# A change to a kernel

A Trainium2 kernel in raw Bass. Each change is traced through the code before it is run; then its result is given, and at the end why.

## The inputs

From the reference program:

~~~python
kernel_name = 'mk_lm_tower_d1_tok_ids512_r4_189e75'
~~~

The reference program's inputs, by name, type and shape:

~~~text
x: int32 [128, 128]
L0_tok_weight: float32 [12500, 128]
L0_tok_num_value: int32 [12500]
L0_tok_is_num: bool [12500]
L0_attn_Wq: float32 [128, 512]
L0_attn_Wkv: float32 [128, 1024]
L0_attn_scale: float32 [8]
L0_attn_mix_pre: float32 [8, 8]
L0_attn_mix_post: float32 [8, 8]
L0_attn_Wout: float32 [512, 128]
L0_attn_bout: float32 [128]
L0_ffn_Wr_sp: float32 [128, 8]
L0_ffn_br_sp: float32 [8]
L0_ffn_Wr_fq: float32 [128, 8]
L0_ffn_br_fq: float32 [8]
L0_ffn_Ws1: float32 [128, 512]
L0_ffn_bs1: float32 [512]
L0_ffn_Ws2: float32 [512, 128]
L0_ffn_bs2: float32 [128]
L0_ffn_W1_sp: float32 [8, 128, 512]
L0_ffn_b1_sp: float32 [8, 512]
L0_ffn_W2_sp: float32 [8, 512, 128]
L0_ffn_b2_sp: float32 [8, 128]
L0_ffn_W1_fq: float32 [8, 128, 512]
L0_ffn_b1_fq: float32 [8, 512]
L0_ffn_W2_fq: float32 [8, 512, 128]
L0_ffn_b2_fq: float32 [8, 128]
~~~

## The kernel

This version passes the check below. Parts that the changes do not touch are left out, as marked.

~~~python
from contextlib import ExitStack
import concourse.bass as bass
from concourse import mybir
F32 = mybir.dt.float32
F32R = mybir.dt.float32r
BF16 = mybir.dt.bfloat16
I32 = mybir.dt.int32
U8 = mybir.dt.uint8
ALU = mybir.AluOpType
ACT = mybir.ActivationFunctionType
X_AXIS = mybir.AxisListType.X
P = 128
VOCAB, D = 12500, 128
B, N = 128, 128
TILES = B * N // P
H, DH = 8, 64
HD = H * DH
HC = HD // P
E, FF = 8, 512
FC = FF // P
CAP = 1280
ROWS = E * CAP
BANKS = 2
RE = BANKS * E
# ... lines 25 to 31 left out
DROPPED = 1 << 20
# ... lines 33 to 35 left out
def need(eng, sem, count, most=None):
    if isinstance(count, int):
        if most is not None:
            count = min(count, most)
        if count <= 0:
            return
    eng.wait_ge(sem, count)
def need_apart(eng, sem, count):
    need(eng, sem, count)
    if not isinstance(count, int):
        eng.nop(nofuse=True)
class Chain:
    def __init__(self, eng, sem):
        self.eng, self.sem, self.n, self.at = eng, sem, 0, None
# ... lines 50 to 66 stand in the diff
        _, _, per, before = self.at
        assert self.n - before == per, (self.n - before, per)
        self.n = before + per * rounds
        self.at = None
def pipelined(eng, step, body, first, last, lead, end, chain=None, per=0):
# ... lines 72 to 82 left out
def build(nc, x, weight, num_value, is_num, Wq, Wkv, scale, mix_pre, mix_post, Wout, bout,
# ... lines 84 to 86 left out
    sent = [nc.dram_tensor(f"sent_{b}", (ROWS, D), F32).ap() for b in ("sp", "fq")]
    answered = [nc.dram_tensor(f"answered_{b}", (ROWS, D), F32).ap() for b in ("sp", "fq")]
    with ExitStack() as whole:
        def keep(name, shape, dt=F32):
            return whole.enter_context(nc.sbuf_tensor(name, shape, dt))
        ident = keep("ident", [P, P])
        h_sb = keep("h_sb", [P, TILES * D])
        ids = keep("ids", [P, B], I32)
        slots = keep("slots", [P, TILES * BANKS], I32)
        gates = keep("gates", [P, TILES * BANKS])
# ... lines 97 to 107 left out
        for which, weights in enumerate(((W1_sp, b1_sp, W2_sp, b2_sp), (W1_fq, b1_fq, W2_fq, b2_fq), (Ws1, bs1, Ws2, bs2))):
            feed_forward(nc, which, *weights, bs2, sent, answered, ident, h_sb, slots, gates, norm2, acc,
                         out.rearrange("b n d -> (b n) d"))
def setup(nc, x, weight, num_value, is_num, Wq, Wkv, scale, mix_pre, mix_post, Wout,
# ... lines 112 to 115 left out
    with ExitStack() as s:
        def sb(name, shape, dt=F32):
            return s.enter_context(nc.sbuf_tensor(name, shape, dt))
        def sem(name):
            return s.enter_context(nc.semaphore(name))
# ... lines 121 to 168 left out
        def _(sp):
# ... lines 170 to 187 left out
        def _(pool):
# ... lines 189 to 205 left out
        def _(act):
            for n, (ps, hi) in enumerate(((ps_m, "M_hi"), (ps_n, "N_hi"))):
                act.wait_ge(s_M, n + 1)
                nc.scalar.activation(mats[hi][:, :], ps[:, :], ACT.Copy).then_inc(s_hi, 1)
            with act.Fori(0, chunks // 2) as i:
                for k in range(2):
# ... lines 212 to 214 left out
                    act.dma_start(t_t[:, bass.ds(i * (2 * CH) + k * CH, CH)], rows[k][:, :]).then_inc(s_put[k], 16)
# ... lines 216 to 218 left out
        def _(pe):
# ... lines 220 to 231 left out
            nc.tensor.transpose(ps_c[:, 256:384], idx_f[:, :], ident[:, :]).then_inc(s_coefd, 1)
# ... lines 233 to 241 left out
        def _(dve):
# ... lines 243 to 245 left out
            nc.vector.tensor_scalar(spre[:, :], pre[:, :], sc[:, 0:1], None, ALU.mult).then_inc(s_coef, 1)
# ... lines 247 to 254 left out
            for w, (src, co) in enumerate(((wqT, cpre), (wo, cpost))):
                for c in range(HC):
                    nc.vector.tensor_tensor(mixed[w * HC + c][:, :, :], src[:, c, :].unsqueeze(1).to_broadcast([P, H, D]),
                                            co[:, c, :].unsqueeze(2).to_broadcast([P, H, D]), ALU.mult).then_inc(s_mixed, 1)
# ... lines 259 to 269 left out
            with dve.Fori(0, chunks // 2) as i:
                link.enter(i, 0, per)
                for k in range(2):
# ... lines 273 to 284 left out
                    need_apart(dve, s_sine, 2 * i + (k + 1))
                    nc.vector.copy_predicated(rows[k][:, :].rearrange("p (r d) -> p r d", r=VC),
                                              mask_c[k][:, :].unsqueeze(2).to_broadcast([VP, VC, D]),
                                              sines[k][:, :].rearrange("p (r d) -> p r d", r=VC)).then_inc(s_done, 1)
# ... lines 289 to 296 stand in the diff
        def pb(name, cols):
            return s.enter_context(nc.psum_tensor(name, [P, cols], F32))
        def sem(name):
            return s.enter_context(nc.semaphore(name))
        got = [sb(f"got{k}", [P, D]) for k in range(8)]
        gi = [sb(f"gi{k}", [P, 4], I32) for k in range(2)]
        x1 = [sb(f"x1_{k}", [P, 2 * D]) for k in range(2)]
        xT_hi = sb("xT_hi", [P, 4, 2 * N], F32R)
        xT_lo = sb("xT_lo", [P, 4, 2 * N], F32R)
# ... lines 306 to 308 left out
        expd = [sb(f"expd{k}", [P, H * N]) for k in range(2)]
        total = [sb(f"total{k}", [P, H]) for k in range(4)]
        rtotal = [sb(f"rtotal{k}", [P, H]) for k in range(2)]
        prob = [sb(f"prob{k}", [P, H * N]) for k in range(2)]
# ... lines 313 to 319 stand in the diff
        mv2 = [sb(f"mv2_{k}", [P, 4, 2]) for k in range(2)]
        var = sb("var", [P, 8])
        rstd = [sb(f"rstd{k}", [P, 8]) for k in range(2)]
        power = sb("power", [P, 8])
        wr = sb("wr", [P, RE])
        br_b = sb("br_b", [P, RE])
        tri = sb("tri", [P, P], BF16)
# ... lines 327 to 347 stand in the diff
        ps_x = pb("ps_x", 512)
        ps_o = pb("ps_o", 512)
        names = ("scored", "copied", "maxed", "expd", "rtot", "normed", "turned", "turn_out", "u_made", "u_out",
                 "pv", "h1", "w_made", "w_hi", "w_lo", "x_made", "x_turned", "xhi", "xlo", "stat1", "stat2",
                 "rstd", "x2", "x2_turned", "x2T", "logit", "logit_out", "chosen", "cum", "cum_out", "routed",
                 "gate_in", "gate_exp", "resid", "const", "cload", "chain", "pchain")
        S = {n: sem("a_" + n) for n in names}
        s_got = [sem(f"a_got{k}") for k in range(8)]
        s_sent = [sem(f"a_sent{k}") for k in range(8)]
        block = s.enter_context(nc.Block())
        def live(i, k):
            return not isinstance(i, int) or 0 <= BODY * i + k < TILES
        def tile(i, k):
            return i * BODY + k
        def group(i, k):
# ... lines 363 to 368 stand in the diff
            sp.dma_start(wr[:, E:RE], Wr_fq).then_inc(S["cload"], 16)
            sp.dma_start(br_b[:, 0:E], br_sp.rearrange("(o e) -> o e", o=1).to_broadcast([P, E])).then_inc(S["cload"], 16)
            sp.dma_start(br_b[:, E:RE], br_fq.rearrange("(o e) -> o e", o=1).to_broadcast([P, E])).then_inc(S["cload"], 16)
            sp.dma_start(bout_b[:, :], bout.rearrange("(o e) -> o e", o=1).to_broadcast([P, D])).then_inc(S["cload"], 16)
        @block.gpsimd
        def _(pool):
            link = Chain(pool, S["pchain"])
            link.inc(nc.gpsimd.memset(power[:, :], -0.5))
# ... lines 377 to 383 stand in the diff
            link(nc.gpsimd.affine_select(out=tri[:, :], in_=tri[:, :], compare_op=ALU.is_ge, fill=0.0,
                                         base=0, pattern=[[1, P]], channel_multiplier=-1))
            pool.wait_ge(S["cload"], 80)
            nc.gpsimd.memset(var[:, :], 1.0).then_inc(S["const"], 1)
# ... lines 388 to 399 stand in the diff
                    nc.gpsimd.indirect_dma_start(
# ... lines 401 to 415 stand in the diff
                    if live(i, k + 4):
                        need(pool, S["stat1"], quad(i, k + 4) + 1)
                    if live(i, k - 8):
                        need(pool, S["stat2"], quad(i, k - 8) + 1)
                    need(pool, S["x_made"], group(i, k), GROUPS)
                    need(pool, S["x2"], group(i, k - 12), GROUPS)
                    if not isinstance(i, int):
                        pool.nop(nofuse=True)
                    m1, m2 = mv1[(k // 4 + 1) % 2], mv2[(k // 4) % 2]
# ... lines 425 to 438 stand in the diff
        @block.tensor
        def _(pe):
            pe.wait_ge(S["const"], 1)
# ... lines 442 to 460 stand in the diff
                    need(pe, S["w_lo"], group(i, k) * 4 + 4)
                    cols = slice(b * N, (b + 1) * N)
                    hi, lo = xT_hi[:, m % 4, cols], xT_lo[:, m % 4, cols]
                    for n, (lhs, rhs) in enumerate(((hi, w_hi), (hi, w_lo), (lo, w_hi))):
                        r = rhs[m % 2][:, b, :, :].rearrange("p g j -> p (g j)")
                        for half in range(2):
                            mm = nc.tensor.matmul(ps_s[:, half * 512:(half + 1) * 512], lhs,
                                                  r[:, half * 512:(half + 1) * 512], start=(n == 0), stop=(n == 2))
                    mm.then_inc(S["scored"], 1)
                if live(i, k - 3):
                    need(pe, S["normed"], tile(i, k - 2))
                    need(pe, S["u_out"], tile(i, k - 3))
# ... lines 473 to 478 stand in the diff
                    for q in (2 * (k % 2), 2 * (k % 2) + 1):
                        need(pe, S["w_lo"], group(i, 2 * m) * 4 + q - 1)
                        for g in (2 * q, 2 * q + 1):
                            o = ps_w[q % 2][:, (g % 2) * 256:(g % 2 + 1) * 256]
# ... lines 483 to 485 left out
                            mm = nc.tensor.matmul(o, M_hi, xT_lo[:, m % 4, :], start=False, stop=True)
                        mm.then_inc(S["w_made"], 1)
                if live(i, k - 4):
                    need(pe, S["turn_out"], tile(i, k - 3))
                    need(pe, S["u_out"], tile(i, k - 3))
# ... lines 491 to 498 stand in the diff
                    mm.then_inc(S["pv"], 1)
                if live(i, k - 3):
                    m, b = (k - 3) // 2, (k - 3) % 2
                    need(pe, S["turn_out"], tile(i, k - 2))
                    cols = slice(b * N, (b + 1) * N)
                    hi, lo = xT_hi[:, m % 4, cols], xT_lo[:, m % 4, cols]
                    for n, (lhs, rhs) in enumerate(((hi, "N_hi"), (hi, "N_lo"), (lo, "N_hi"))):
                        for half in range(2):
# ... lines 507 to 520 stand in the diff
                    for b in range(4):
                        mm = nc.tensor.transpose(ps_x[:, b * N:(b + 1) * N], x2[(k - 10 + b) % 8][:, :], ident[:, :])
                    mm.then_inc(S["x2_turned"], 1)
            pipelined(pe, step, BODY, FIRST, LAST, LEAD, END)
        @block.scalar
        def _(act):
            def step(i, k):
                j = k % 4
                def exps(heads):
                    for g in heads:
                        ins = nc.scalar.activation(expd[(k - 1) % 2][:, g * N:(g + 1) * N],
                                                   masked[(k - 1) % 2][:, g * N:(g + 1) * N], ACT.Exp,
# ... lines 533 to 552 stand in the diff
                    exps(range(0, 3))
                if live(i, k - 3):
                    need(act, S["turned"], tile(i, k - 2))
                    need(act, S["pv"], tile(i, k - 4))
                    nc.scalar.activation(probT[(k - 3) % 2][:, :], ps_ut[:, :], ACT.Copy).then_inc(S["turn_out"], 1)
                if live(i, 2 * (k // 2 + 1)):
                    m = k // 2 + 1
                    for q in (2 * (k % 2), 2 * (k % 2) + 1):
                        need(act, S["w_made"], group(i, 2 * m) * 4 + q + 1)
                        need(act, S["scored"], tile(i, 2 * m) - 2)
# ... lines 563 to 572 stand in the diff
        def _(dve):
            link = Chain(dve, S["chain"])
            dve.wait_ge(S["const"], 1)
            link(nc.vector.tensor_copy(rank[:, :], rank_i[:, :]))
# ... lines 577 to 649 stand in the diff
                        need(dve, S["w_hi"], group(i, 2 * m) * 4 + q + 1)
# ... lines 651 to 667 stand in the diff
                        n2 = norm2[:, bass.ds(tile(i, k - 10) * 2, 8)].rearrange("p (t c) -> p t c", c=2)
# ... lines 669 to 704 stand in the diff
    routed = which < 2
    name = ("sp", "fq", "sh")[which]
    G = 2 * P
    EACH = ROWS // E // G if routed else B * N // G
    GROUPS = EACH * E if routed else EACH
    BODY, FIRST, LAST = (2 * EACH, 1, GROUPS // (2 * EACH) - 1) if routed else (4, 1, GROUPS // 4 - 1)
    RING = EACH if routed else 2
    LOADS = 64
    with ExitStack() as s:
        def sb(n, shape, dt=F32):
            return s.enter_context(nc.sbuf_tensor(f"{name}_{n}", shape, dt))
        def sem(n):
            return s.enter_context(nc.semaphore(f"{name}_{n}"))
# ... lines 718 to 724 left out
        xT_hi = [sb(f"xT_hi{k}", [P, G], F32R) for k in range(2)]
        xT_lo = [sb(f"xT_lo{k}", [P, G], F32R) for k in range(2)]
# ... lines 727 to 731 left out
        ps_x = [s.enter_context(nc.psum_tensor(f"{name}_ps_x{k}", [P, 512], F32)) for k in range(2)]
        ps_h = [s.enter_context(nc.psum_tensor(f"{name}_ps_h{k}", [P, FC, G], F32)) for k in range(2)]
        ps_o = [s.enter_context(nc.psum_tensor(f"{name}_ps_o{k}", [P, 512], F32)) for k in range(2)]
        S = {n: sem(n) for n in ("w_hi", "w_lo", "rows", "turned", "xhi", "xlo", "up", "gelu", "down", "part",
                                 "out", "added", "index")}
        s_w = [sem(f"w{k}") for k in range(2)]
        s_in = [sem(f"in{k}") for k in range(RING)] if routed else []
# ... lines 739 to 741 left out
        def live(i, k):
            return not isinstance(i, int) or 0 <= BODY * i + k < GROUPS
        def group(i, k):
            return i * BODY + k
# ... lines 746 to 754 left out
        def tile(i, t):
            return i * (BODY * TILES // GROUPS) + t
# ... lines 757 to 761 left out
        def _(sp):
            if which == 0:
                sp.dma_start(part[0][:, 0, :], bs2.rearrange("(o d) -> o d", o=1).to_broadcast([P, D])).then_inc(S["index"], 16)
            def step(i, k):
# ... lines 766 to 780 left out
                if routed and live(i, k + 4):
                    need(sp, S["turned"], group(i, k + 4) - RING + 1)
                    sp.dma_start(rows[(k + 4) % RING][:, :, :],
                                 dram_rows(sent[which], i, k + 4)).then_inc(s_in[(k + 4) % RING], 16)
# ... lines 785 to 792 left out
        def _(pe):
            def step(i, k):
                if live(i, k + 1):
# ... lines 796 to 801 left out
                    for b in range(2):
                        mm = nc.tensor.transpose(ps_x[c][:, b * P:(b + 1) * P], rows[(k + 1) % RING][:, b, :], ident[:, :])
                    mm.then_inc(S["turned"], 1)
                if live(i, k):
# ... lines 806 to 809 left out
                    for f in range(FC):
# ... lines 811 to 813 left out
                        mm = nc.tensor.matmul(ps_h[c][:, f, :], hi, xT_lo[c][:, :], start=False, stop=True)
                    mm.then_inc(S["up"], 1)
                if live(i, k - 1):
# ... lines 817 to 819 left out
                    for b in range(2):
                        for f in range(FC):
                            mm = nc.tensor.matmul(ps_o[c][:, b * D:(b + 1) * D], hid[c][:, f, b * P:(b + 1) * P],
# ... lines 823 to 826 left out
        def _(act):
            def step(i, k):
# ... lines 829 to 833 left out
                if live(i, k):
# ... lines 835 to 837 left out
                    for f in range(FC):
                        ins = nc.scalar.activation(hid[c][:, f, :], ps_h[c][:, f, :], ACT.Gelu, bias=b1_c[side(k)][:, f:f + 1])
# ... lines 840 to 842 left out
        def _(dve):
            def step(i, k):
                a = k + 2
                if opens(a) and live(i, a):
                    c = side(a)
                    e = expert(i, a)
                    dve.wait_ge(s_w[c], (i + a // EACH // 2 + 1) * LOADS if routed else LOADS)
# ... lines 850 to 852 left out
                    nc.vector.tensor_tensor(w1_lo[c][:, :], w1[c][:, :], w1_hi[c][:, :].bitcast(F32), ALU.subtract).then_inc(S["w_lo"], 1)
                if not routed and live(i, k + 2):
                    need(dve, S["turned"], group(i, k) + 1)
                    for b in range(2):
                        t = tile(i, 2 * (k + 2) + b)
                        ins = nc.vector.tensor_scalar(rows[k % 2][:, b, :], h_sb[:, bass.ds(t * D, D)],
                                                      norm2[:, bass.ds(t * 2, 1)], norm2[:, bass.ds(t * 2 + 1, 1)],
                                                      ALU.subtract, ALU.mult)
                    ins.then_inc(S["rows"], 1)
                if live(i, k + 1):
                    c = (k + 1) % 2
                    need(dve, S["xhi"], group(i, k) + 2)
                    nc.vector.tensor_tensor(xT_lo[c][:, :], ps_x[c][:, 0:G], xT_hi[c][:, :].bitcast(F32), ALU.subtract).then_inc(S["xlo"], 1)
                if which == 1 and live(i, k - 1):
                    for t in gathered(k - 1):
# ... lines 868 to 870 left out
                        nc.vector.scalar_tensor_tensor(a, back[t % 8][:, :], gates[:, bass.ds(n * 2, 1)], a,
                                                       ALU.mult, ALU.add).then_inc(S["added"], 1)
                if live(i, k - 1):
                    c = (k - 1) % 2
                    if which == 2:
                        need(dve, S["out"], group(i, k) - 2)
                        for b in range(2):
# ... lines 878 to 880 left out
                            ins = nc.vector.scalar_tensor_tensor(part[c][:, b, :], back[t % 8][:, :], gates[:, bass.ds(n * 2 + 1, 1)],
                                                                 acc[:, bass.ds(n * D, D)], ALU.mult, ALU.add)
                        ins.then_inc(S["part"], 1)
# ... lines 884 to 890 left out
                    nc.vector.tensor_tensor(res[c][:, :, :], ps_o[c][:, 0:G].rearrange("p (b d) -> p b d", b=2), plus,
                                            ALU.add).then_inc(S["out"], 1)
            pipelined(dve, step, BODY, FIRST, LAST, 4, GROUPS + 2)
        @block.gpsimd
        def _(pool):
            if which == 0:
                pool.wait_ge(S["index"], 16)
                per = TILES // 16
                with pool.Fori(0, 16) as i:
                    at = bass.ds(i * (per * D), per * D)
                    nc.gpsimd.tensor_tensor(acc[:, at].rearrange("p (t d) -> p t d", t=per),
                                            h_sb[:, at].rearrange("p (t d) -> p t d", t=per),
                                            part[0][:, 0, :].unsqueeze(1).to_broadcast([P, per, D]), ALU.add).then_inc(S["added"], 1)
# ... lines 904 to 906 left out
            def step(i, k):
# ... lines 908 to 916 left out
                nc.gpsimd.tensor_copy(back_i[c][:, 0:2 * len(ts)], slots[:, bass.ds(tile(i, ts[0]) * 2, 2 * len(ts))]).then_inc(S["index"], 1)
                need_apart(pool, S["index"], group(i, a) + 1)
                for n, t in enumerate(ts):
                    if which == 1:
                        need_apart(pool, S["added"], tile(i, t) - 7)
                    nc.gpsimd.indirect_dma_start(back[t % 8][:, :], None, answered[bank],
# ... lines 923 to 930 stand in the diff
        "L0_ffn_b1_sp", "L0_ffn_W2_sp", "L0_ffn_b2_sp", "L0_ffn_W1_fq", "L0_ffn_b1_fq", "L0_ffn_W2_fq", "L0_ffn_b2_fq"]
def kernel(**inputs):
    import numpy as np
# ... lines 934 to 945 left out
~~~

## The check

Each version is built for the chip and then run in the instruction-level simulator with its race detector on. The run must end, and the outputs must be finite and agree with the reference within bounds. A version can fail by a data race, a semaphore race, a deadlock, NaN or inf, wrong values, a read of memory that it has not written, or a refusal by the build. The simulator fills memory that was never written with NaN and refuses most reads of bytes that still belong to an earlier tile.

## Change 1, to the kernel above

~~~diff
--- before.py
+++ after.py
@@ -50,17 +50,17 @@
     def inc(self, ins):
         self.n += 1
         ins.then_inc(self.sem, 1)
-    def wait(self):
+    def wait(self, apart=False):
         if self.at is None:
             self.eng.wait_ge(self.sem, self.n)
         else:
             i, first, per, before = self.at
             self.eng.wait_ge(self.sem, i * per + (self.n - first * per))
-    def __call__(self, ins, apart=False):
+            if apart:
+                self.eng.nop(nofuse=True)
+    def __call__(self, ins):
         self.inc(ins)
         self.wait()
-        if apart and self.at is not None:
-            self.eng.nop(nofuse=True)
     def enter(self, i, first, per):
         self.at = (i, first, per, self.n)
     def leave(self, rounds):
@@ -289,8 +289,10 @@
                 link.leave(chunks // 2)
 def attention(nc, bout, Wr_sp, br_sp, Wr_fq, br_fq, table, sent, ident, h_sb, ids, slots, gates, norm2,
               mats, masked, off_diag):
-    BODY, FIRST, LAST, LEAD, END = 8, 3, 14, 12, TILES + 18
+    BODY, FIRST, LAST, LEAD, END = 16, 2, 7, 12, TILES + 21
     GROUPS, QUADS = TILES // 2, TILES // 4
+    BATCH = 8
+    LOGIT_COL, CUM_COL = D, D + BATCH * RE
     with ExitStack() as s:
         def sb(name, shape, dt=F32):
             return s.enter_context(nc.sbuf_tensor(name, shape, dt))
@@ -313,7 +315,7 @@
         probT = [sb(f"probT{k}", [P, H * N]) for k in range(2)]
         u = [sb(f"u{k}", [P, H * D]) for k in range(2)]
         bout_b = sb("bout_b", [P, D])
-        x2 = [sb(f"x2_{k}", [P, D]) for k in range(8)]
+        x2 = [sb(f"x2_{k}", [P, D]) for k in range(16)]
         x2T = sb("x2T", [P, 4 * N])
         stat = [sb(f"stat{k}", [P, 6]) for k in range(8)]
         mv1 = [sb(f"mv1_{k}", [P, 4, 2]) for k in range(2)]
@@ -327,21 +329,20 @@
         ones = sb("ones", [P, P], BF16)
         rank = sb("rank", [P, E])
         rank_i = sb("rank_i", [P, E], I32)
-        logits = sb("logits", [P, 4 * RE])
-        work = sb("work", [P, 4 * RE])
-        work2 = sb("work2", [P, 4 * RE])
-        expo = sb("expo", [P, 4 * RE])
-        chosen = sb("chosen", [P, 4 * RE], BF16)
-        counts = sb("counts", [P, 8 * RE])
-        before = sb("before", [P, 5 * RE])
-        top = sb("top", [P, 8])
-        gate = sb("gate", [P, 8])
-        key = sb("key", [P, 8])
-        place = sb("place", [P, 8])
-        slot = sb("slot", [P, 8])
-        over = sb("over", [P, 8])
-        kept = sb("kept", [P, 8])
-        to_row = [sb(f"to_row{k}", [P, 8], I32) for k in range(2)]
+        logits = sb("logits", [P, BATCH * RE])
+        work = sb("work", [P, BATCH * RE])
+        work2 = sb("work2", [P, BATCH * RE])
+        expo = sb("expo", [P, BATCH * RE])
+        chosen = sb("chosen", [P, (BATCH + 1) * RE], BF16)
+        counts = sb("counts", [P, (BATCH + 1) * RE])
+        carry = sb("carry", [P, RE])
+        top = sb("top", [P, BATCH * BANKS])
+        gate = sb("gate", [P, BATCH * BANKS])
+        key = sb("key", [P, BATCH * BANKS])
+        place = sb("place", [P, BATCH * BANKS])
+        slot = sb("slot", [P, BATCH * BANKS])
+        over = sb("over", [P, BATCH * BANKS])
+        to_row = [sb(f"to_row{k}", [P, BATCH * BANKS], I32) for k in range(2)]
         ps_s = pb("ps_s", H * N)
         ps_ut = pb("ps_ut", H * D)
         ps_w = [pb(f"ps_w{k}", 512) for k in range(2)]
@@ -363,6 +364,10 @@
             return i * (BODY // 2) + k // 2
         def quad(i, k):
             return i * (BODY // 4) + k // 4
+        def batch(i, k):
+            return i * (BODY // BATCH) + k // BATCH
+        def landed(i, k):
+            return (i * (BODY // 8) + k // 8 + 1) * 16
         @block.sync
         def _(sp):
             sp.dma_start(wr[:, 0:E], Wr_sp).then_inc(S["cload"], 16)
@@ -377,7 +382,8 @@
             link.inc(nc.gpsimd.memset(ones[:, :], 1.0))
             link.inc(nc.gpsimd.memset(tri[:, :], 1.0))
             link.inc(nc.gpsimd.iota(rank_i[:, :], [[-1, E]], base=E, channel_multiplier=0))
-            link.inc(nc.gpsimd.memset(before[:, :], 0.0))
+            link.inc(nc.gpsimd.memset(carry[:, :], 0.0))
+            link.inc(nc.gpsimd.memset(chosen[:, :], 0.0))
             for m in (*mv1, *mv2):
                 link.inc(nc.gpsimd.memset(m[:, :, :], 1.0))
             link.wait()
@@ -388,12 +394,19 @@
             pool.wait_ge(S["const"], 1)
             def step(i, k):
                 j = k % 4
+                if live(i, k - 2):
+                    need(pool, S["rtot"], tile(i, k - 1))
+                    need(pool, S["turned"], tile(i, k - 3))
+                    nc.gpsimd.tensor_tensor(prob[k % 2][:, :].rearrange("p (g j) -> p g j", g=H),
+                                            expd[k % 2][:, :].rearrange("p (g j) -> p g j", g=H),
+                                            rtotal[k % 2][:, :].unsqueeze(2).to_broadcast([P, H, N]),
+                                            ALU.mult).then_inc(S["normed"], 1)
                 if live(i, k + 10):
                     if (k + 10) % 4 == 0:
                         q = quad(i, k + 10)
                         if (not isinstance(i, int)) or q >= 2:
                             for b in range(4):
-                                pool.wait_ge(s_got[(k + 10 + b) % 8], (i + (k + 10 + b) // 8) * 16)
+                                pool.wait_ge(s_got[(k + 10 + b) % 8], landed(i, k + 2 + b))
                         link(nc.gpsimd.tensor_copy(gi[((k + 10) // 4) % 2][:, :], ids[:, bass.ds(tile(i, k + 10), 4)]))
                     need(pool, S["x_made"], group(i, k + 2) + 1)
                     need_apart(pool, S["resid"], tile(i, k + 3))
@@ -401,15 +414,8 @@
                         got[(k + 10) % 8][:, :], None, table,
                         bass.IndirectOffsetOnAxis(ap=gi[((k + 10) // 4) % 2][:, (k + 10) % 4:(k + 10) % 4 + 1], axis=0),
                     ).then_inc(s_got[(k + 10) % 8], 16)
-                if live(i, k - 2):
-                    need(pool, S["rtot"], tile(i, k - 1))
-                    need(pool, S["turned"], tile(i, k - 3))
-                    nc.gpsimd.tensor_tensor(prob[k % 2][:, :].rearrange("p (g j) -> p g j", g=H),
-                                            expd[k % 2][:, :].rearrange("p (g j) -> p g j", g=H),
-                                            rtotal[k % 2][:, :].unsqueeze(2).to_broadcast([P, H, N]),
-                                            ALU.mult).then_inc(S["normed"], 1)
                 if live(i, k + 7):
-                    pool.wait_ge(s_got[(k + 7) % 8], (i + ((k + 7) // 8 + 1)) * 16)
+                    pool.wait_ge(s_got[(k + 7) % 8], landed(i, k + 7))
                     nc.gpsimd.tensor_tensor(h_sb[:, bass.ds(tile(i, k + 7) * D, D)], got[(k + 7) % 8][:, :],
                                             bout_b[:, :], ALU.add).then_inc(S["resid"], 1)
                 if j == 0 and (live(i, k + 4) or live(i, k - 8)):
@@ -425,14 +431,15 @@
                     link.inc(nc.gpsimd.tensor_scalar(var[:, 0:4], m1[:, :, 1], 1.0, EPS, ALU.mult, ALU.add))
                     link(nc.gpsimd.tensor_scalar(var[:, 4:8], m2[:, :, 1], 1.0, EPS, ALU.mult, ALU.add))
                     nc.gpsimd.tensor_tensor(rstd[(k // 4) % 2][:, :], var[:, :], power[:, :], ALU.pow).then_inc(S["rstd"], 1)
-                if live(i, k - 14):
-                    need_apart(pool, S["routed"], quad(i, k - 14) + 1)
+                if live(i, k - 21):
+                    t = k - 21
+                    need_apart(pool, S["routed"], batch(i, t) + 1)
                     for b in range(BANKS):
-                        c = ((k - 14) % 4) * BANKS + b
+                        c = (t % BATCH) * BANKS + b
                         nc.gpsimd.indirect_dma_start(
-                            sent[b], bass.IndirectOffsetOnAxis(ap=to_row[((k - 14) // 4) % 2][:, c:c + 1], axis=0),
-                            x2[(k - 14) % 8][:, :], None, bounds_check=ROWS - 1, oob_is_err=False,
-                        ).then_inc(s_sent[(k - 14) % 8], 16)
+                            sent[b], bass.IndirectOffsetOnAxis(ap=to_row[(t // BATCH) % 2][:, c:c + 1], axis=0),
+                            x2[t % 16][:, :], None, bounds_check=ROWS - 1, oob_is_err=False,
+                        ).then_inc(s_sent[t % 8], 16)
             pipelined(pool, step, BODY, FIRST, LAST, LEAD, END, link, PCHAIN)
             for k in range(8):
                 pool.wait_ge(s_sent[k], TILES // 8 * 32)
@@ -442,19 +449,21 @@
             def step(i, k):
                 j = k % 4
                 if j == 0 and live(i, k - 12):
-                    q = quad(i, k - 12)
-                    need(pe, S["x2T"], q + 1)
+                    need(pe, S["x2T"], quad(i, k - 12) + 1)
                     need(pe, S["h1"], tile(i, k - 4), TILES)
                     for b in range(4):
-                        mm = nc.tensor.matmul(ps_o[:, 128 + b * RE:128 + (b + 1) * RE], x2T[:, b * N:(b + 1) * N],
-                                              wr[:, :], start=True, stop=True)
+                        c = LOGIT_COL + ((k - 12) % BATCH + b) * RE
+                        mm = nc.tensor.matmul(ps_o[:, c:c + RE], x2T[:, b * N:(b + 1) * N], wr[:, :], start=True, stop=True)
                     mm.then_inc(S["logit"], 1)
-                if j == 1 and live(i, k - 13):
-                    q = quad(i, k - 13)
-                    need(pe, S["chosen"], q + 1)
+                if k % BATCH == 2 and live(i, k - 18):
+                    need(pe, S["chosen"], batch(i, k - 18) + 1)
                     need(pe, S["h1"], tile(i, k - 4), TILES)
-                    nc.tensor.matmul(ps_o[:, 192:192 + 4 * RE], tri[:, :], chosen[:, :], start=True, stop=True)
-                    nc.tensor.matmul(ps_o[:, 256:256 + 4 * RE], ones[:, :], chosen[:, :], start=True, stop=True).then_inc(S["cum"], 1)
+                    end = CUM_COL + (BATCH + 1) * RE
+                    nc.tensor.matmul(ps_o[:, CUM_COL:end], tri[:, :], chosen[:, :], start=True, stop=False)
+                    for d in range(1, BATCH + 1):
+                        mm = nc.tensor.matmul(ps_o[:, CUM_COL + d * RE:end], ones[:, :], chosen[:, 0:(BATCH + 1 - d) * RE],
+                                              start=False, stop=(d == BATCH))
+                    mm.then_inc(S["cum"], 1)
                 if live(i, k):
                     m, b = k // 2, k % 2
                     need(pe, S["copied"], tile(i, k))
@@ -473,6 +482,14 @@
                     for g in range(H):
                         mm = nc.tensor.transpose(ps_ut[:, g * N:(g + 1) * N], prob[(k - 3) % 2][:, g * N:(g + 1) * N], ident[:, :])
                     mm.then_inc(S["turned"], 1)
+                if k % 2 and live(i, k + 3):
+                    m = group(i, k + 3)
+                    need(pe, S["x_made"], m + 1)
+                    need(pe, S["xlo"], m)
+                    need(pe, S["x2T"], quad(i, k - 11) + 1, QUADS)
+                    for b in range(2):
+                        mm = nc.tensor.transpose(ps_x[:, b * N:(b + 1) * N], x1[((k + 3) // 2) % 2][:, b * D:(b + 1) * D], ident[:, :])
+                    mm.then_inc(S["x_turned"], 1)
                 if live(i, 2 * (k // 2 + 1)):
                     m = k // 2 + 1
                     need(pe, S["xlo"], group(i, 2 * m) + 1)
@@ -491,8 +508,8 @@
                     need(pe, S["h1"], tile(i, k - 4))
                     if j == 0 and live(i, k - 12):
                         need(pe, S["logit_out"], quad(i, k - 12) + 1)
-                    if j == 1 and live(i, k - 13):
-                        need(pe, S["cum_out"], quad(i, k - 13) + 1)
+                    if k % BATCH == 2 and live(i, k - 18):
+                        need(pe, S["cum_out"], batch(i, k - 18) + 1)
                     for g in range(H):
                         mm = nc.tensor.matmul(ps_o[:, 0:D], probT[k % 2][:, g * N:(g + 1) * N],
                                               u[k % 2][:, g * D:(g + 1) * D], start=(g == 0), stop=(g == H - 1))
@@ -507,14 +524,6 @@
                             mm = nc.tensor.matmul(ps_ut[:, half * 512:(half + 1) * 512], lhs,
                                                   mats[rhs][:, half * 512:(half + 1) * 512], start=(n == 0), stop=(n == 2))
                     mm.then_inc(S["u_made"], 1)
-                if k % 2 and live(i, k + 3):
-                    m = group(i, k + 3)
-                    need(pe, S["x_made"], m + 1)
-                    need(pe, S["xlo"], m)
-                    need(pe, S["x2T"], quad(i, k - 11) + 1, QUADS)
-                    for b in range(2):
-                        mm = nc.tensor.transpose(ps_x[:, b * N:(b + 1) * N], x1[((k + 3) // 2) % 2][:, b * D:(b + 1) * D], ident[:, :])
-                    mm.then_inc(S["x_turned"], 1)
                 if j == 2 and live(i, k - 10):
                     need(pe, S["x2"], group(i, k - 10) + 2)
                     need(pe, S["xlo"], group(i, k + 2) + 1, GROUPS)
@@ -533,20 +542,15 @@
                                                    bias=nmax[(k - 1) % 2][:, g:g + 1],
                                                    accum_out=total[(k - 1) % 4][:, g:g + 1])
                     return ins
+                if live(i, k - 4):
+                    need(act, S["u_made"], tile(i, k - 3))
+                    need(act, S["pv"], tile(i, k - 5))
+                    nc.scalar.activation(u[k % 2][:, :], ps_ut[:, :], ACT.Copy).then_inc(S["u_out"], 1)
                 if j == 3 and live(i, k - 11):
                     q = quad(i, k - 11)
                     need(act, S["x2_turned"], q + 1)
                     need(act, S["logit"], q)
                     nc.scalar.activation(x2T[:, :], ps_x[:, :], ACT.Copy).then_inc(S["x2T"], 1)
-                if k % 2 == 0 and live(i, k + 2):
-                    m = group(i, k + 2)
-                    need(act, S["x_turned"], m + 1)
-                    need(act, S["u_made"], tile(i, k + 2) - 6)
-                    nc.scalar.activation(xT_hi[:, (k // 2 + 1) % 4, :], ps_x[:, 0:2 * N], ACT.Copy).then_inc(S["xhi"], 1)
-                if live(i, k - 4):
-                    need(act, S["u_made"], tile(i, k - 3))
-                    need(act, S["pv"], tile(i, k - 5))
-                    nc.scalar.activation(u[k % 2][:, :], ps_ut[:, :], ACT.Copy).then_inc(S["u_out"], 1)
                 if live(i, k - 1):
                     need(act, S["maxed"], tile(i, k))
                     need(act, S["normed"], tile(i, k - 2))
@@ -563,10 +567,15 @@
                         nc.scalar.activation(w_hi[m % 2][:, :, 2 * q:2 * q + 2, :].rearrange("p b g j -> p g b j"),
                                              ps_w[q % 2][:, :].rearrange("p (g b j) -> p g b j", g=2, b=2),
                                              ACT.Copy).then_inc(S["w_hi"], 1)
+                if k % 2 and live(i, k + 3):
+                    m = group(i, k + 3)
+                    need(act, S["x_turned"], m + 1)
+                    need(act, S["u_made"], tile(i, k + 3) - 6)
+                    nc.scalar.activation(xT_hi[:, ((k + 3) // 2) % 4, :], ps_x[:, 0:2 * N], ACT.Copy).then_inc(S["xhi"], 1)
                 if live(i, k - 1):
                     exps(range(3, 8)).then_inc(S["expd"], 1)
-                if j == 0 and live(i, k - 12):
-                    need(act, S["gate_in"], quad(i, k - 12) + 1)
+                if k % BATCH == 1 and live(i, k - 17):
+                    need(act, S["gate_in"], batch(i, k - 17) + 1)
                     nc.scalar.activation(expo[:, :], work[:, :], ACT.Exp).then_inc(S["gate_exp"], 1)
             pipelined(act, step, BODY, FIRST, LAST, LEAD, END)
         @block.vector
@@ -577,73 +586,37 @@
             def by_expert(t):
                 return t[:, :].rearrange("p (n e) -> p n e", e=E)
             def over_experts(t):
-                return t[:, :].unsqueeze(2).to_broadcast([P, 4 * BANKS, E])
+                return t[:, :].unsqueeze(2).to_broadcast([P, BATCH * BANKS, E])
             def step(i, k):
                 j = k % 4
                 if live(i, k - 2):
                     need(dve, S["expd"], tile(i, k - 1))
                     need(dve, S["normed"], tile(i, k - 3))
                     nc.vector.reciprocal(rtotal[k % 2][:, :], total[(k - 2) % 4][:, :]).then_inc(S["rtot"], 1)
-                routing = j == 0 and live(i, k - 12)
-                if routing:
+                if j == 0 and live(i, k - 12):
+                    c = (k - 12) % BATCH * RE
                     need(dve, S["logit"], quad(i, k - 12) + 1)
-                    nc.vector.tensor_tensor(logits[:, :].rearrange("p (t e) -> p t e", t=4),
-                                            ps_o[:, 128:128 + 4 * RE].rearrange("p (t e) -> p t e", t=4),
+                    nc.vector.tensor_tensor(logits[:, c:c + 4 * RE].rearrange("p (t e) -> p t e", t=4),
+                                            ps_o[:, LOGIT_COL + c:LOGIT_COL + c + 4 * RE].rearrange("p (t e) -> p t e", t=4),
                                             br_b[:, :].unsqueeze(1).to_broadcast([P, 4, RE]), ALU.add).then_inc(S["logit_out"], 1)
-                placing = j == 1 and live(i, k - 13)
-                if placing:
-                    need(dve, S["cum"], quad(i, k - 13) + 1)
-                    nc.vector.tensor_copy(counts[:, :], ps_o[:, 192:192 + 8 * RE]).then_inc(S["cum_out"], 1)
-                if k % 2 == 0 and live(i, k + 2):
-                    m = group(i, k + 2)
-                    need(dve, S["xhi"], m + 1)
-                    c = (k // 2 + 1) % 4
-                    nc.vector.tensor_tensor(xT_lo[:, c, :], ps_x[:, 0:2 * N], xT_hi[:, c, :].bitcast(F32), ALU.subtract).then_inc(S["xlo"], 1)
+                if k % BATCH == 2 and live(i, k - 18):
+                    need(dve, S["cum"], batch(i, k - 18) + 1)
+                    nc.vector.tensor_tensor(counts[:, :].rearrange("p (t e) -> p t e", e=RE),
+                                            ps_o[:, CUM_COL:CUM_COL + (BATCH + 1) * RE].rearrange("p (t e) -> p t e", e=RE),
+                                            carry[:, :].unsqueeze(1).to_broadcast([P, BATCH + 1, RE]), ALU.add).then_inc(S["cum_out"], 1)
+                route = iter(router(i, k))
                 if live(i, k):
                     need(dve, S["scored"], tile(i, k + 1))
                     need_apart(dve, S["expd"], tile(i, k - 1))
                     nc.vector.copy_predicated(masked[k % 2][:, :].rearrange("p (g j) -> p g j", g=H),
                                               off_diag[:, :].unsqueeze(1).to_broadcast([P, H, N]),
                                               ps_s[:, :].rearrange("p (g j) -> p g j", g=H)).then_inc(S["copied"], 1)
+                next(route, None)
+                if live(i, k):
                     need(dve, S["copied"], tile(i, k + 1))
                     nc.vector.tensor_reduce(nmax[k % 2][:, :], masked[k % 2][:, :].rearrange("p (g j) -> p g j", g=H),
                                             X_AXIS, ALU.max, negate=True).then_inc(S["maxed"], 1)
-                if routing:
-                    need(dve, S["logit_out"], quad(i, k - 12) + 1)
-                    link(nc.vector.tensor_reduce(top[:, :], by_expert(logits), X_AXIS, ALU.max))
-                    link.inc(nc.vector.tensor_tensor(by_expert(work2), by_expert(logits), over_experts(top), ALU.is_equal))
-                    nc.vector.tensor_tensor(by_expert(work), by_expert(logits), over_experts(top), ALU.subtract).then_inc(S["gate_in"], 1)
-                    link.wait()
-                    link(nc.vector.tensor_tensor(by_expert(work2), by_expert(work2),
-                                                 rank[:, :].unsqueeze(1).to_broadcast([P, 4 * BANKS, E]), ALU.mult))
-                    link(nc.vector.tensor_reduce(key[:, :], by_expert(work2), X_AXIS, ALU.max))
-                    nc.vector.tensor_tensor(by_expert(chosen), rank[:, :].unsqueeze(1).to_broadcast([P, 4 * BANKS, E]),
-                                            over_experts(key), ALU.is_equal).then_inc(S["chosen"], 1)
-                if placing:
-                    need(dve, S["cum_out"], quad(i, k - 13) + 1)
-                    need(dve, S["gate_exp"], quad(i, k - 13) + 1)
-                    link(nc.vector.tensor_reduce(gate[:, :], by_expert(expo), X_AXIS, ALU.add))
-                    link.inc(nc.vector.reciprocal(gate[:, :], gate[:, :]))
-                    for t in range(4):
-                        link(nc.vector.tensor_tensor(before[:, (t + 1) * RE:(t + 2) * RE], before[:, t * RE:(t + 1) * RE],
-                                                     counts[:, (4 + t) * RE:(5 + t) * RE], ALU.add))
-                    link(nc.vector.tensor_tensor(counts[:, 0:4 * RE], counts[:, 0:4 * RE], before[:, 0:4 * RE], ALU.add))
-                    link.inc(nc.vector.tensor_copy(before[:, 0:RE], before[:, 4 * RE:5 * RE]))
-                    link(nc.vector.tensor_tensor(work2[:, :], counts[:, 0:4 * RE], chosen[:, :], ALU.mult))
-                    link(nc.vector.tensor_reduce(place[:, :], by_expert(work2), X_AXIS, ALU.add))
-                    link.inc(nc.vector.tensor_scalar(key[:, :], key[:, :], -float(CAP), float(ROWS - 1), ALU.mult, ALU.add))
-                    link.inc(nc.vector.tensor_scalar(over[:, :], place[:, :], CAP + 0.5, float(DROPPED), ALU.is_gt, ALU.mult))
-                    link.inc(nc.vector.tensor_scalar(kept[:, :], place[:, :], CAP + 0.5, None, ALU.is_lt))
-                    link(nc.vector.tensor_scalar(slot[:, :], place[:, :], float(CAP), None, ALU.min))
-                    link(nc.vector.tensor_tensor(slot[:, :], slot[:, :], key[:, :], ALU.add))
-                    c = tile(i, k - 13) * BANKS
-                    link.inc(nc.vector.tensor_copy(slots[:, bass.ds(c, 8)], slot[:, :]))
-                    link.inc(nc.vector.tensor_tensor(gates[:, bass.ds(c, 8)], kept[:, :], gate[:, :], ALU.mult))
-                    q = quad(i, k - 13)
-                    if (not isinstance(i, int)) or q >= 2:
-                        for b in range(4):
-                            dve.wait_ge(s_sent[(k - 13 + b) % 8], (i + (k - 13) // 8) * 32)
-                    nc.vector.tensor_tensor(to_row[((k - 13) // 4) % 2][:, :], slot[:, :], over[:, :], ALU.add).then_inc(S["routed"], 1)
+                next(route, None)
                 if live(i, 2 * (k // 2 + 1)):
                     m = k // 2 + 1
                     for q in (2 * (k % 2), 2 * (k % 2) + 1):
@@ -651,17 +624,18 @@
                         dst, hi = (w[m % 2][:, :, 2 * q:2 * q + 2, :].rearrange("p b g j -> p g b j") for w in (w_lo, w_hi))
                         nc.vector.tensor_tensor(dst, ps_w[q % 2][:, :].rearrange("p (g b j) -> p g b j", g=2, b=2),
                                                 hi.bitcast(F32), ALU.subtract).then_inc(S["w_lo"], 1)
+                next(route, None)
                 if j in (1, 2) and live(i, k - 8 - (j == 1)):
                     t0 = k - 8 - (j == 1)
                     if j == 1:
                         need(dve, S["rstd"], quad(i, k) + 2)
                     for b in range(2):
                         t = t0 + b
-                        if (not isinstance(i, int)) or tile(i, t) >= 8:
-                            dve.wait_ge(s_sent[t % 8], (i + t // 8) * 32)
+                        if (not isinstance(i, int)) or tile(i, t) >= 16:
+                            dve.wait_ge(s_sent[t % 8], BANKS * landed(i, t - 16))
                         a = ((t // 4) % 2, t % 4)
                         mean, rs = mv2[a[0]][:, a[1], 0:1], rstd[a[0]][:, 4 + a[1]:5 + a[1]]
-                        ins = nc.vector.tensor_scalar(x2[t % 8][:, :], h_sb[:, bass.ds(tile(i, t) * D, D)], mean, rs,
+                        ins = nc.vector.tensor_scalar(x2[t % 16][:, :], h_sb[:, bass.ds(tile(i, t) * D, D)], mean, rs,
                                                       ALU.subtract, ALU.mult)
                     ins.then_inc(S["x2"], 1)
                     if j == 2:
@@ -669,36 +643,94 @@
                         a = ((k - 10) // 4) % 2
                         link.inc(nc.vector.tensor_copy(n2[:, :, 0], mv2[a][:, :, 0]))
                         link.inc(nc.vector.tensor_copy(n2[:, :, 1], rstd[a][:, 4:8]))
-                if k % 2 and live(i, k + 3):
+                if k % 2 == 0 and live(i, k + 4):
                     need(dve, S["rstd"], quad(i, k) + 2)
-                    need(dve, S["x_turned"], group(i, k + 1))
+                    need(dve, S["x_turned"], group(i, k + 2))
                     for b in range(2):
-                        t = k + 3 + b
+                        t = k + 4 + b
                         a = ((t // 4) % 2, t % 4)
                         mean, rs = mv1[a[0]][:, a[1], 0:1], rstd[(t // 4 - 1) % 2][:, a[1]:a[1] + 1]
-                        ins = nc.vector.tensor_scalar(x1[((k + 3) // 2) % 2][:, b * D:(b + 1) * D], got[t % 8][:, :], mean, rs,
+                        ins = nc.vector.tensor_scalar(x1[((k + 4) // 2) % 2][:, b * D:(b + 1) * D], got[t % 8][:, :], mean, rs,
                                                       ALU.subtract, ALU.mult)
                     ins.then_inc(S["x_made"], 1)
                 if live(i, k + 8):
-                    dve.wait_ge(s_got[k % 8], (i + (k // 8 + 2)) * 16)
-                    link(nc.vector.bn_stats(stat[j][:, :], got[k % 8][:, :]), apart=True)
+                    dve.wait_ge(s_got[k % 8], landed(i, k + 8))
+                    link.inc(nc.vector.bn_stats(stat[j][:, :], got[k % 8][:, :]))
+                if live(i, k - 4):
+                    hk = h_sb[:, bass.ds(tile(i, k - 4) * D, D)]
+                    need(dve, S["pv"], tile(i, k - 3))
+                    need(dve, S["resid"], tile(i, k - 3))
+                    nc.vector.tensor_tensor(hk, ps_o[:, 0:D], hk, ALU.add).then_inc(S["h1"], 1)
+                if live(i, k + 8):
+                    link.wait(apart=True)
                     ins = nc.vector.bn_aggr(mv1[((k + 8) // 4) % 2][:, k % 4, :], stat[j][:, :])
                     if j == 3:
                         ins.then_inc(S["stat1"], 1)
                     else:
                         link.inc(ins)
                 if live(i, k - 4):
-                    hk = h_sb[:, bass.ds(tile(i, k - 4) * D, D)]
-                    need(dve, S["pv"], tile(i, k - 3))
-                    need(dve, S["resid"], tile(i, k - 3))
-                    nc.vector.tensor_tensor(hk, ps_o[:, 0:D], hk, ALU.add).then_inc(S["h1"], 1)
                     need_apart(dve, S["h1"], tile(i, k - 3))
-                    link(nc.vector.bn_stats(stat[4 + j][:, :], hk), apart=True)
+                    link.inc(nc.vector.bn_stats(stat[4 + j][:, :], hk))
+                if k % 2 and live(i, k + 3):
+                    need(dve, S["xhi"], group(i, k + 3) + 1)
+                    c = ((k + 3) // 2) % 4
+                    nc.vector.tensor_tensor(xT_lo[:, c, :], ps_x[:, 0:2 * N], xT_hi[:, c, :].bitcast(F32), ALU.subtract).then_inc(S["xlo"], 1)
+                if live(i, k - 4):
+                    link.wait(apart=True)
                     ins = nc.vector.bn_aggr(mv2[((k - 4) // 4) % 2][:, k % 4, :], stat[4 + j][:, :])
                     if j == 3:
                         ins.then_inc(S["stat2"], 1)
                     else:
                         link.inc(ins)
+                for _ in route:
+                    pass
+            def router(i, k):
+                at = k % BATCH
+                if not live(i, k - 16 - at):
+                    return
+                if at == 0:
+                    need(dve, S["logit_out"], quad(i, k - 12) + 1)
+                    link.inc(nc.vector.tensor_reduce(top[:, :], by_expert(logits), X_AXIS, ALU.max))
+                    yield
+                    link.wait()
+                    link.inc(nc.vector.tensor_tensor(by_expert(work2), by_expert(logits), over_experts(top), ALU.is_equal))
+                    nc.vector.tensor_tensor(by_expert(work), by_expert(logits), over_experts(top), ALU.subtract).then_inc(S["gate_in"], 1)
+                    yield
+                    link.wait()
+                    link.inc(nc.vector.tensor_tensor(by_expert(work2), by_expert(work2),
+                                                     rank[:, :].unsqueeze(1).to_broadcast([P, BATCH * BANKS, E]), ALU.mult))
+                if at == 1:
+                    link.wait()
+                    link.inc(nc.vector.tensor_reduce(key[:, :], by_expert(work2), X_AXIS, ALU.max))
+                    yield
+                    link.wait()
+                    nc.vector.tensor_tensor(by_expert(chosen)[:, 0:BATCH * BANKS, :], rank[:, :].unsqueeze(1).to_broadcast([P, BATCH * BANKS, E]),
+                                            over_experts(key), ALU.is_equal).then_inc(S["chosen"], 1)
+                if at == 2:
+                    need(dve, S["cum_out"], batch(i, k - 18) + 1)
+                    link.inc(nc.vector.tensor_tensor(work2[:, :], counts[:, 0:BATCH * RE], chosen[:, 0:BATCH * RE], ALU.mult))
+                    link.inc(nc.vector.tensor_copy(carry[:, :], counts[:, BATCH * RE:(BATCH + 1) * RE]))
+                    yield
+                    link.wait()
+                    link.inc(nc.vector.tensor_scalar(key[:, :], key[:, :], -float(CAP), float(ROWS - 1), ALU.mult, ALU.add))
+                    link.inc(nc.vector.tensor_reduce(place[:, :], by_expert(work2), X_AXIS, ALU.add))
+                    yield
+                    need(dve, S["gate_exp"], batch(i, k - 18) + 1)
+                    link.inc(nc.vector.tensor_reduce(gate[:, :], by_expert(expo), X_AXIS, ALU.add))
+                if at == 3:
+                    link.wait()
+                    link.inc(nc.vector.reciprocal(gate[:, :], gate[:, :]))
+                    link.inc(nc.vector.tensor_scalar(over[:, :], place[:, :], CAP + 0.5, float(DROPPED), ALU.is_gt, ALU.mult))
+                    yield
+                    link.wait()
+                    link.inc(nc.vector.scalar_tensor_tensor(slot[:, :], place[:, :], float(CAP), key[:, :], ALU.min, ALU.add))
+                    c = tile(i, k - 19) * BANKS
+                    link.inc(nc.vector.scalar_tensor_tensor(gates[:, bass.ds(c, BATCH * BANKS)], place[:, :], CAP + 0.5, gate[:, :],
+                                                            ALU.is_lt, ALU.mult))
+                    yield
+                    link.wait()
+                    link.inc(nc.vector.tensor_copy(slots[:, bass.ds(c, BATCH * BANKS)], slot[:, :]))
+                    nc.vector.tensor_tensor(to_row[((k - 19) // BATCH) % 2][:, :], slot[:, :], over[:, :], ALU.add).then_inc(S["routed"], 1)
             pipelined(dve, step, BODY, FIRST, LAST, LEAD, END, link, VCHAIN)
             link.wait()
 def feed_forward(nc, which, W1, b1, W2, b2, bs2, sent, answered, ident, h_sb, slots, gates, norm2, acc, out):
@@ -923,8 +955,8 @@
                                                  bass.IndirectOffsetOnAxis(ap=back_i[c][:, 2 * n + bank:2 * n + bank + 1], axis=0)
                                                  ).then_inc(s_back[t % 8], 16)
             pipelined(pool, step, BODY, FIRST, LAST, 4, GROUPS + 2)
-PCHAIN = 6
-VCHAIN = 74
+PCHAIN = 12
+VCHAIN = 92
 _INS = ["x", "L0_tok_weight", "L0_tok_num_value", "L0_tok_is_num", "L0_attn_Wq", "L0_attn_Wkv", "L0_attn_scale",
         "L0_attn_mix_pre", "L0_attn_mix_post", "L0_attn_Wout", "L0_attn_bout", "L0_ffn_Wr_sp", "L0_ffn_br_sp",
         "L0_ffn_Wr_fq", "L0_ffn_br_fq", "L0_ffn_Ws1", "L0_ffn_bs1", "L0_ffn_Ws2", "L0_ffn_bs2", "L0_ffn_W1_sp",
~~~

### Trace

1. Hunks in order.
- Chain: the nop moves from `__call__` to `wait(apart)`.
- Constants: BODY 8 to 16, FIRST 2, LAST 7, END TILES+21; BATCH 8 and two ps_o column bases are new.
- Buffers: `x2` 8 to 16 slots; routing tiles grow to 8-tile batches; `carry` replaces `before`; `kept` goes.
- `batch` and `landed` helpers; memsets of `carry` and `chosen`.
- Pool: prob multiply moves first; sends go from k-14 to k-21 with `x2[t % 16]` and `s_sent[t % 8]`.
- PE: logits at a batch offset, a cumulative matmul chain, x1 transposes moved earlier.
- Act: u copy, xT_hi and gate exp move.
- DVE: routing becomes a generator; x2 writes use `t % 16`; bn and xlo work is reordered.
- PCHAIN 12, VCHAIN 92.

2. Do the chain constants match the assert in `leave`? Pool per 16 steps: 4 gi copies and 4 times 2 var ops, giving 12. DVE: n2 copies 8, bn_stats 32, non-last bn_aggr 24, giving 64. The router per batch gives 3 + 1 + 5 + 5 = 14, twice is 28. The sum is 92. Both agree.

3. Are all sections live in the loop? The interior of `pipelined` is left out; reading the loop as steps 32 to 111, k-21 is at least 11 and k+10 at most 121. The last send, tile 127, is at step 148, and END is 149. Buffer parities hold, since 16 divides by 8 and by 2*BATCH.

4. Is the cumulative sum right? `chosen` has 9 blocks of 16 columns; the last stays zero from the memset. The `tri` matmul with start=True covers columns 256 to 399 of ps_o. Each d adds `ones @ chosen[0:(9-d)*RE]` from column 256 + 16d. Block 3 receives tri of block 3 and totals of 2, 1, 0; block 8 receives the total of all eight. Starting the group clears the whole bank's written bits, as the Trainium skill's PSUM page says, but not the data; logits at 128 to 255 need no accumulation later. `carry` is added in `counts` and refreshed from block 8. This is sound.

5. Could the PE and DVE meet on ps_o's bank? Logits wait on `h1`, and the following pv waits on `logit_out`; cum likewise waits on `h1` and pv on `cum_out`. At step 136 no pv follows the logits; the next ps_o write, cum at step 138, waits on `chosen`, made after `logit_out`. Closed.

6. Do moved waits form a cycle? PE odd step k needs `x_made` of tile k+3 (DVE step k-1), `xlo` of the group before (DVE k-2), and `x2T` quad(k-11)+1, which act issues at step k, j = 3, needing `x2_turned` from PE step k-1. Act's u copy needs u_made from PE k-1. DVE x_made at even k needs rstd from pool at j = 0, which needs stat1 from DVE k-1. DVE's x2 wait for t-16 needs pool step t+5, while DVE is at t+7 at the earliest (t0+1 at j = 2). No cycle.

7. Does the router read fresh data? Each yield is followed by `link.wait()`; `gate` waits on `gate_exp`, `work2` at position 2 waits on `cum_out`. `min(place, CAP) + key`, `place < CAP + 0.5` times gate, and `over` keep the old formulas. The to_row rewrite for batch base b0+16 comes at step b0+35; x2 waits at b0+33 and b0+34 already cover sends through tile b0+11, so the removed s_sent wait is covered.

8. Every user of `x2` must agree on 16 slots. DVE writes `x2[t % 16][:, :]`; pool sends `x2[t % 16][:, :]`. The PE transpose under `if j == 2 and live(i, k - 10)` is printed outside the diff: `x2[(k - 10 + b) % 8][:, :]`. The hunk `-507,14` ends at line 520 and the next starts at 533, so lines 521 to 523 keep `% 8`.
Trips by hand:
- Step 10: tiles 0..3, read x2[0..3]; correct.
- Step 14: tiles 4..7, read x2[4..7]; correct.
- Step 18: tiles 8..11 were written to x2[8..11]; the PE reads x2[0..3], which hold tiles 0..3.
- Step 22: tiles 12..15 are read as tiles 4..7.
- Step 26: tiles 16..19 overwrite x2[0..3] at steps 25 and 26; correct again.
- Step 66 (tiles 56..59, 56 % 16 = 8): reads x2[0..3] holding tiles 48..51.
- Step 134: tiles 124..127 (124 % 16 = 12): reads x2[4..7], tiles 116..119.
So every second octet gets the router logits of the tile eight earlier. x2[0..7] are written before these reads, so nothing is NaN or unwritten.

9. Is the stray read also a race? PE step 18 reads x2[0..3]; DVE rewrites x2[0] at step 25, after its own h1 at step 24, which waited for pv issued after that transpose in PE order, and matmuls complete in program order. Ordered. The read follows the DVE write through the `x2` count. Thus no race from this; the numbers are simply another token's.

10. Effect: logits decide `top`, `key`, `chosen`, slots and gates, so 64 of 128 tiles choose experts from the wrong row's normalised value. The sent rows use the correct x2, but reach wrong experts with wrong gates. Values stay finite, and the output differs clearly for half the tokens.

11. Does s_sent[t % 8] with 16 slots let another send meet a wait? In the steady part, pool's send of t-8 at step t+13 follows a `rtot` wait on DVE step t+13, later than the wait at about t+8. In the tail no `rtot` wait exists from step 130. Tile 124 at DVE step 133 waits s_sent[4] >= 32 * 14 for tile 108 (sent at pool step 129), while tile 116's send at pool step 137 needs only `routed` >= 15, given at DVE step 131. So both may be in flight on one semaphore, a hazard the DMA page warns of. It is a possible semaphore race in the tail, depending on how far pool runs ahead and on whether the detector orders increments of one queue.

12. The new operands are SBUF or single-PSUM inputs on DVE, legal. SBUF growth is some 4 KiB for x2 plus small routing tiles; the total cannot be formed from the printed lines.

13. Weighing: the `% 8` read is certain on every schedule and gives finite wrong routing for half the tiles. The tail wait on s_sent is the second, less certain fault. The forecast is wrong values.

Verdict before the run: it gives wrong values (chance of passing: 3 in 100).

### Result

The version failed with a semaphore race.

~~~text
SemaphoreRace: DVE (I-10146) waits for semaphore $169 a_sent4 >= 448, which can be met by Pool (I-1801) (incremented it to 432), Pool (I-1804) (incremented it to 448) and also by Pool (I-1864) (incremented it to 464), Pool (I-1867) (incremented it to 480): on hardware the wait may pass after either.
~~~

## Trying a fix

Step 11 found the race: DVE's `a_sent4 >= 448` guards tile 124 and counts sends through tile 108, at 432 and 448, while tile 116's sends, 464 and 480, may be in flight. A semaphore per `x2` slot orders them. Step 8's `% 8` transpose read, a second fault, is mended too.

~~~diff
--- before.py
+++ after.py
@@ -355,5 +355,5 @@
         S = {n: sem("a_" + n) for n in names}
         s_got = [sem(f"a_got{k}") for k in range(8)]
-        s_sent = [sem(f"a_sent{k}") for k in range(8)]
+        s_sent = [sem(f"a_sent{k}") for k in range(16)]
         block = s.enter_context(nc.Block())
         def live(i, k):
@@ -440,8 +440,8 @@
                             sent[b], bass.IndirectOffsetOnAxis(ap=to_row[(t // BATCH) % 2][:, c:c + 1], axis=0),
                             x2[t % 16][:, :], None, bounds_check=ROWS - 1, oob_is_err=False,
-                        ).then_inc(s_sent[t % 8], 16)
+                        ).then_inc(s_sent[t % 16], 16)
             pipelined(pool, step, BODY, FIRST, LAST, LEAD, END, link, PCHAIN)
-            for k in range(8):
-                pool.wait_ge(s_sent[k], TILES // 8 * 32)
+            for k in range(16):
+                pool.wait_ge(s_sent[k], TILES // 16 * 32)
         @block.tensor
         def _(pe):
@@ -529,5 +529,5 @@
                     need(pe, S["xlo"], group(i, k + 2) + 1, GROUPS)
                     for b in range(4):
-                        mm = nc.tensor.transpose(ps_x[:, b * N:(b + 1) * N], x2[(k - 10 + b) % 8][:, :], ident[:, :])
+                        mm = nc.tensor.transpose(ps_x[:, b * N:(b + 1) * N], x2[(k - 10 + b) % 16][:, :], ident[:, :])
                     mm.then_inc(S["x2_turned"], 1)
             pipelined(pe, step, BODY, FIRST, LAST, LEAD, END)
@@ -633,5 +633,5 @@
                         t = t0 + b
                         if (not isinstance(i, int)) or tile(i, t) >= 16:
-                            dve.wait_ge(s_sent[t % 8], BANKS * landed(i, t - 16))
+                            dve.wait_ge(s_sent[t % 16], (i + t // 16) * 32)
                         a = ((t // 4) % 2, t % 4)
                         mean, rs = mv2[a[0]][:, a[1], 0:1], rstd[a[0]][:, 4 + a[1]:5 + a[1]]
~~~

Tile 124 now waits for 224 on `s_sent[12]`: seven earlier tiles with two sends each. The next increments there are tile 124's own, which follow the wait through `x2`, `chosen` and `routed`. Each semaphore ends at 256. The transposes read the slot that DVE wrote. Eight more semaphores are needed; index 169 in the message suggests room below 256. A further fault in the reordered work could still show, but a pass is likelier. Chance of passing: 84 in 100.

The patched version stopped with an error in the simulator.

~~~text
RuntimeError: Attempt to update semaphore #118 sh_back6 in software dma but it must start at 0 and instead its value is 84
~~~

### A second try, on top of the first

The patch fell short in its semaphore count. Eight more `a_sent` semaphores push `sh_back6` onto #118. With `a_sent4` at #169, the 38 names in `S` and `a_got0` to `a_got7`, attention starts at #119. So #118 likely was setup's last semaphore, handed out again without a reset once fresh numbers ran out, and it still holds 84. This repair adds no semaphore. The eight and their counts return. Pool instead waits, before sending tile t, for the `x2` group of tile t + 8. DVE writes that group after its wait for the sends of t - 8, so increments 464 and 480 for tile 116 follow the `>= 448` wait of tile 124. The cap `GROUPS` serves the last eight tiles. The transpose mend stays.

~~~diff
--- before.py
+++ after.py
@@ -355,5 +355,5 @@
         S = {n: sem("a_" + n) for n in names}
         s_got = [sem(f"a_got{k}") for k in range(8)]
-        s_sent = [sem(f"a_sent{k}") for k in range(16)]
+        s_sent = [sem(f"a_sent{k}") for k in range(8)]
         block = s.enter_context(nc.Block())
         def live(i, k):
@@ -434,4 +434,5 @@
                 if live(i, k - 21):
                     t = k - 21
+                    need(pool, S["x2"], group(i, t + 8) + 1, GROUPS)
                     need_apart(pool, S["routed"], batch(i, t) + 1)
                     for b in range(BANKS):
@@ -440,8 +441,8 @@
                             sent[b], bass.IndirectOffsetOnAxis(ap=to_row[(t // BATCH) % 2][:, c:c + 1], axis=0),
                             x2[t % 16][:, :], None, bounds_check=ROWS - 1, oob_is_err=False,
-                        ).then_inc(s_sent[t % 16], 16)
+                        ).then_inc(s_sent[t % 8], 16)
             pipelined(pool, step, BODY, FIRST, LAST, LEAD, END, link, PCHAIN)
-            for k in range(16):
-                pool.wait_ge(s_sent[k], TILES // 16 * 32)
+            for k in range(8):
+                pool.wait_ge(s_sent[k], TILES // 8 * 32)
         @block.tensor
         def _(pe):
@@ -633,5 +634,5 @@
                         t = t0 + b
                         if (not isinstance(i, int)) or tile(i, t) >= 16:
-                            dve.wait_ge(s_sent[t % 16], (i + t // 16) * 32)
+                            dve.wait_ge(s_sent[t % 8], BANKS * landed(i, t - 16))
                         a = ((t // 4) % 2, t % 4)
                         mean, rs = mv2[a[0]][:, a[1], 0:1], rstd[a[0]][:, 4 + a[1]:5 + a[1]]
~~~

Pool sends tile t at step t + 21, and DVE writes tile t + 8 by step t + 17, so the new wait closes no cycle. In the tail, tile 116 needs a count of 63 and tiles from 118 on need 64, which DVE reaches at step 134. The semaphore count equals that of the version which ran before. The remaining risk is a fault that both stopped runs hid, in the routing. Chance of passing: 86 in 100.

The patched version passed the check.

The passing run bears out the added `need(pool, S["x2"], ...)` wait together with `x2[(k - 10 + b) % 16]`; neither was run alone, nor was the patched version run on a chip. The patch cures the race and undoes nothing of the change. It binds beyond existing waits just for tiles 116 to 119, which lose a possible overlap with DVE's last `x2` writes. Try 1's room "below 256" and try 2's owner of #118 are guesses at left-out lines.

## Why change 1 failed

An increment that a `>=` wait on DMA increments did not count must be ordered after that wait, or after the increments that it counted. The original 8-slot ring kept this: the next increment of a semaphore came from tile t itself, after its `x2` write.

The Trainium skill's DMA page says that 16 engines post +1 independently, and that two DMAs in flight on one semaphore can fill each other's count. On a chip (not run) DVE could then overwrite `x2[12]` while tile 108's send still reads it. This rests on that page and the message.

The first try's run showed a second rule, also on that page: a semaphore must be 0 at its first use in a software DMA, as the message puts it. Later stages draw on the same supply, so a larger ring of semaphores can break a stage that the patch never touches.

The trace in hindsight. Step 11 reached the very pair with the right steps. It then called it "possible", depending "on how far pool runs ahead and on whether the detector orders increments of one queue". Step 13 put the certain wrong values first. The printed code already settled it: no wait orders Pool step 137 behind DVE step 133, and DMAs on one queue do not complete in order. The run stopped there before any output was compared.

Step 7 closed the removed `s_sent` wait with `x2` waits at b0+33 and b0+34. For the last `to_row` rewrite, at step 139, these would be steps 137 and 138, where no `x2` is written. That rewrite rests on the `x2` waits for tiles 120 to 127, and step 11 itself leaves those for 124 to 127 unsound; the patched version makes them sound. Step 7's "Each yield is followed by `link.wait()`" is not exact either: the second yield at position 2 is followed by the `gate_exp` wait, which is enough there.

Step 8's fault is real by the code, `x2[(k - 10 + b) % 8]` against 16 slots, but no run shows its effect. The patched version has `% 16` there.

To carry over. When a ring of buffers grows but its completion semaphores do not, check in the tail as well as the loop that each increment that a wait does not count is ordered after that wait or after the increments that it counts. One ordered after neither is a semaphore race to the detector, met before wrong outputs are compared. Before adding semaphores instead, count what later stages still need.
